# Finer signalling of the per-tile magnitude and zero-flag steps between ScalarE and VectorE in the states phase

A Trainium2 kernel in raw Bass, reviewed for correctness before it was run.

## The reference

~~~python
import numpy as np
import jax
import jax.numpy as jnp
def _softmax(x, axis=-1):
    return jax.nn.softmax(x, axis=axis)
def _gelu(x):
    return jax.nn.gelu(x, approximate=True)
def _silu(x):
    return jax.nn.silu(x)
def _sigmoid(x):
    return jax.nn.sigmoid(x)
def _layernorm(x, axis=-1, eps=1e-5):
    m = jnp.mean(x, axis=axis, keepdims=True)
    v = jnp.var(x, axis=axis, keepdims=True)
    return (x - m) / jnp.sqrt(v + eps)
def _scatter_add(tgt, idx, src, axis=0):
    return tgt.at[idx].add(src)
def _segment_sum(src, seg, n):
    return jax.ops.segment_sum(src, seg, n)
kernel_name = 'mk_dlrm_tower_d1_rec_c0a25e'
def setup_inputs(seed: int = 0):
    np.random.seed(seed)
    _w = jnp.asarray
    def _rec_inputs():
        import jax
        import jax.numpy as jnp
        _tk = jax.random.key(seed)
        ids = jnp.stack([jax.random.randint(jax.random.fold_in(_tk, 200 + f), (1024,), 0, v, jnp.int32) for f, v in enumerate([1000000, 10000, 10000, 100000])], axis=1)
        tbl_0 = 0.05 * jax.random.normal(jax.random.fold_in(_tk, 500 + 0), (1000000, 4), jnp.float32)
        tbl_1 = 0.05 * jax.random.normal(jax.random.fold_in(_tk, 500 + 1), (10000, 4), jnp.float32)
        tbl_2 = 0.05 * jax.random.normal(jax.random.fold_in(_tk, 500 + 2), (10000, 4), jnp.float32)
        tbl_3 = 0.05 * jax.random.normal(jax.random.fold_in(_tk, 500 + 3), (100000, 4), jnp.float32)
        _rk = jax.random.fold_in(_tk, 7)
        r_x = 7.22013e-05 + 1.00017 * jax.random.normal(jax.random.fold_in(_rk, 101), (1024, 2048), jnp.float32)
        W_top1 = 0.0197642 * jax.random.normal(jax.random.fold_in(_tk, 801), (2560, 512), jnp.float32)
        W_top2 = 0.0441942 * jax.random.normal(jax.random.fold_in(_tk, 802), (512, 256), jnp.float32)
        W_top3 = 0.0625 * jax.random.normal(jax.random.fold_in(_tk, 803), (256, 1), jnp.float32)
        b_top1 = jnp.zeros((512,), jnp.float32)
        b_top2 = jnp.zeros((256,), jnp.float32)
        return r_x, ids, tbl_0, tbl_1, tbl_2, tbl_3, W_top1, b_top1, W_top2, b_top2, W_top3
    r_x, ids, tbl_0, tbl_1, tbl_2, tbl_3, W_top1, b_top1, W_top2, b_top2, W_top3 = _rec_inputs()
    def _L0_rec_setup():
        import jax, jax.numpy as jnp
        import numpy as np
        B, IN, HID, D, N, OUT = (4096, 2048, 2048, 512, 4, 512)
        H = 8
        HD = D // H
        def _ln(x, g, b):
            m = x.mean(-1, keepdims=True)
            v = ((x - m) ** 2).mean(-1, keepdims=True)
            return (x - m) / jnp.sqrt(v + 1e-05) * g + b
        key = jax.random.key(seed)
        ks = jax.random.split(key, 32)
        def nrm(k, shape, scale=0.02):
            return jax.random.normal(k, shape, jnp.float32) * scale
        inp = {}
        inp['x'] = jax.random.normal(ks[0], (B, IN), jnp.float32)
        inp['strength'] = jax.random.uniform(ks[1], (B, N, N), jnp.float32)
        for t, i in (('er', 2), ('ei', 4)):
            inp[t + '_W1'] = nrm(ks[i], (HID, IN))
            inp[t + '_b1'] = jnp.zeros((HID,), jnp.float32)
            inp[t + '_g1'] = jnp.ones((HID,), jnp.float32)
            inp[t + '_be1'] = jnp.zeros((HID,), jnp.float32)
            inp[t + '_W2'] = nrm(ks[i + 1], (N * D, HID))
            inp[t + '_b2'] = jnp.zeros((N * D,), jnp.float32)
        names = ['Wq_r', 'Wq_i', 'Wk_r', 'Wk_i', 'Wv_r', 'Wv_i', 'Wo_r', 'Wo_i']
        for j, nm in enumerate(names):
            inp[nm] = nrm(ks[6 + j], (D, D))
            inp['b' + nm[1:]] = jnp.zeros((D,), jnp.float32)
        inp['int_Wr'] = jnp.tile(jnp.eye(D, dtype=jnp.float32)[None], (N, 1, 1))
        inp['int_Wi'] = jnp.zeros((N, D, D), jnp.float32)
        inp['meas_Mr'] = nrm(ks[20], (OUT, D), 1.0 / np.sqrt(D))
        inp['meas_Mi'] = nrm(ks[21], (OUT, D), 1.0 / np.sqrt(D))
        inp['post_W'] = nrm(ks[22], (OUT, OUT))
        inp['post_b'] = jnp.zeros((OUT,), jnp.float32)
        inp['post_g'] = jnp.ones((OUT,), jnp.float32)
        inp['post_be'] = jnp.zeros((OUT,), jnp.float32)
        return inp
    _L0_rec_all = _L0_rec_setup()
    _L0_rec_in = {k: v for k, v in _L0_rec_all.items() if k in ('er_W1', 'er_b1', 'er_g1', 'er_be1', 'er_W2', 'er_b2', 'ei_W1', 'ei_b1', 'ei_g1', 'ei_be1', 'ei_W2', 'ei_b2', 'Wq_r', 'bq_r', 'Wq_i', 'bq_i', 'Wk_r', 'bk_r', 'Wk_i', 'bk_i', 'Wv_r', 'bv_r', 'Wv_i', 'bv_i', 'Wo_r', 'bo_r', 'Wo_i', 'bo_i', 'int_Wr', 'int_Wi', 'meas_Mr', 'meas_Mi', 'post_W', 'post_b', 'post_g', 'post_be', )}
    del _L0_rec_all
    return {
        "r_x": r_x,
        "ids": ids,
        "tbl_0": tbl_0,
        "tbl_1": tbl_1,
        "tbl_2": tbl_2,
        "tbl_3": tbl_3,
        "W_top1": W_top1,
        "b_top1": b_top1,
        "W_top2": W_top2,
        "b_top2": b_top2,
        "W_top3": W_top3,
        "L0_rec_er_W1": _L0_rec_in["er_W1"],
        "L0_rec_er_b1": _L0_rec_in["er_b1"],
        "L0_rec_er_g1": _L0_rec_in["er_g1"],
        "L0_rec_er_be1": _L0_rec_in["er_be1"],
        "L0_rec_er_W2": _L0_rec_in["er_W2"],
        "L0_rec_er_b2": _L0_rec_in["er_b2"],
        "L0_rec_ei_W1": _L0_rec_in["ei_W1"],
        "L0_rec_ei_b1": _L0_rec_in["ei_b1"],
        "L0_rec_ei_g1": _L0_rec_in["ei_g1"],
        "L0_rec_ei_be1": _L0_rec_in["ei_be1"],
        "L0_rec_ei_W2": _L0_rec_in["ei_W2"],
        "L0_rec_ei_b2": _L0_rec_in["ei_b2"],
        "L0_rec_Wq_r": _L0_rec_in["Wq_r"],
        "L0_rec_bq_r": _L0_rec_in["bq_r"],
        "L0_rec_Wq_i": _L0_rec_in["Wq_i"],
        "L0_rec_bq_i": _L0_rec_in["bq_i"],
        "L0_rec_Wk_r": _L0_rec_in["Wk_r"],
        "L0_rec_bk_r": _L0_rec_in["bk_r"],
        "L0_rec_Wk_i": _L0_rec_in["Wk_i"],
        "L0_rec_bk_i": _L0_rec_in["bk_i"],
        "L0_rec_Wv_r": _L0_rec_in["Wv_r"],
        "L0_rec_bv_r": _L0_rec_in["bv_r"],
        "L0_rec_Wv_i": _L0_rec_in["Wv_i"],
        "L0_rec_bv_i": _L0_rec_in["bv_i"],
        "L0_rec_Wo_r": _L0_rec_in["Wo_r"],
        "L0_rec_bo_r": _L0_rec_in["bo_r"],
        "L0_rec_Wo_i": _L0_rec_in["Wo_i"],
        "L0_rec_bo_i": _L0_rec_in["bo_i"],
        "L0_rec_int_Wr": _L0_rec_in["int_Wr"],
        "L0_rec_int_Wi": _L0_rec_in["int_Wi"],
        "L0_rec_meas_Mr": _L0_rec_in["meas_Mr"],
        "L0_rec_meas_Mi": _L0_rec_in["meas_Mi"],
        "L0_rec_post_W": _L0_rec_in["post_W"],
        "L0_rec_post_b": _L0_rec_in["post_b"],
        "L0_rec_post_g": _L0_rec_in["post_g"],
        "L0_rec_post_be": _L0_rec_in["post_be"],
    }
def reference(r_x, ids, tbl_0, tbl_1, tbl_2, tbl_3, W_top1, b_top1, W_top2, b_top2, W_top3, L0_rec_er_W1, L0_rec_er_b1, L0_rec_er_g1, L0_rec_er_be1, L0_rec_er_W2, L0_rec_er_b2, L0_rec_ei_W1, L0_rec_ei_b1, L0_rec_ei_g1, L0_rec_ei_be1, L0_rec_ei_W2, L0_rec_ei_b2, L0_rec_Wq_r, L0_rec_bq_r, L0_rec_Wq_i, L0_rec_bq_i, L0_rec_Wk_r, L0_rec_bk_r, L0_rec_Wk_i, L0_rec_bk_i, L0_rec_Wv_r, L0_rec_bv_r, L0_rec_Wv_i, L0_rec_bv_i, L0_rec_Wo_r, L0_rec_bo_r, L0_rec_Wo_i, L0_rec_bo_i, L0_rec_int_Wr, L0_rec_int_Wi, L0_rec_meas_Mr, L0_rec_meas_Mi, L0_rec_post_W, L0_rec_post_b, L0_rec_post_g, L0_rec_post_be):
    import jax
    import jax.numpy as jnp
    def _L0_rec_ref(x, strength, er_W1, er_b1, er_g1, er_be1, er_W2, er_b2, ei_W1, ei_b1, ei_g1, ei_be1, ei_W2, ei_b2, Wq_r, bq_r, Wq_i, bq_i, Wk_r, bk_r, Wk_i, bk_i, Wv_r, bv_r, Wv_i, bv_i, Wo_r, bo_r, Wo_i, bo_i, int_Wr, int_Wi, meas_Mr, meas_Mi, post_W, post_b, post_g, post_be):
        import jax, jax.numpy as jnp
        import numpy as np
        B, IN, HID, D, N, OUT = (4096, 2048, 2048, 512, 4, 512)
        H = 8
        HD = D // H
        def _ln(x, g, b):
            m = x.mean(-1, keepdims=True)
            v = ((x - m) ** 2).mean(-1, keepdims=True)
            return (x - m) / jnp.sqrt(v + 1e-05) * g + b
        Bsz = x.shape[0]
        def enc(W1, b1, g, be, W2, b2):
            h = jax.nn.gelu(_ln(x @ W1.T + b1, g, be), approximate=False)
            return (h @ W2.T + b2).reshape(Bsz, N, D)
        sr = enc(er_W1, er_b1, er_g1, er_be1, er_W2, er_b2)
        si = enc(ei_W1, ei_b1, ei_g1, ei_be1, ei_W2, ei_b2)
        def heads(t):
            return t.reshape(Bsz, N, H, HD).transpose(0, 2, 1, 3)
        qr = heads(sr @ Wq_r.T + bq_r)
        qi = heads(si @ Wq_i.T + bq_i)
        kr = heads(sr @ Wk_r.T + bk_r)
        ki = heads(si @ Wk_i.T + bk_i)
        vr = heads(sr @ Wv_r.T + bv_r)
        vi = heads(si @ Wv_i.T + bv_i)
        ar = jnp.einsum('bhnd,bhmd->bhnm', qr, kr) + jnp.einsum('bhnd,bhmd->bhnm', qi, ki)
        ai = jnp.einsum('bhnd,bhmd->bhnm', qi, kr) - jnp.einsum('bhnd,bhmd->bhnm', qr, ki)
        mag = jnp.sqrt(ar ** 2 + ai ** 2 + 1e-08) * HD ** (-0.5)
        w = jax.nn.softmax(mag, axis=-1)
        out_r = jnp.einsum('bhnm,bhmd->bhnd', w, vr).transpose(0, 2, 1, 3).reshape(Bsz, N, D)
        out_i = jnp.einsum('bhnm,bhmd->bhnd', w, vi).transpose(0, 2, 1, 3).reshape(Bsz, N, D)
        attn_r = out_r @ Wo_r.T + bo_r
        attn_i = out_i @ Wo_i.T + bo_i
        R = jnp.einsum('bnd,ned->bne', attn_r, int_Wr) - jnp.einsum('bnd,ned->bne', attn_i, int_Wi)
        I = jnp.einsum('bnd,ned->bne', attn_r, int_Wi) + jnp.einsum('bnd,ned->bne', attn_i, int_Wr)
        Ri, Ii = (R[:, :, None, :], I[:, :, None, :])
        Rj, Ij = (R[:, None, :, :], I[:, None, :, :])
        phase = jnp.arctan2(Ii * Rj - Ri * Ij, Ri * Rj + Ii * Ij)
        f = jnp.cos(phase) * strength[..., None]
        sup_r = jnp.einsum('bijd,bjd->bd', f, R)
        sup_i = jnp.einsum('bijd,bjd->bd', f, I)
        norm = jnp.sqrt(jnp.sum(sup_r ** 2 + sup_i ** 2, axis=-1, keepdims=True) + 1e-08)
        sup_r = sup_r / norm
        sup_i = sup_i / norm
        mr = sup_r @ meas_Mr.T - sup_i @ meas_Mi.T
        mi = sup_r @ meas_Mi.T + sup_i @ meas_Mr.T
        amp = jnp.sqrt(mr ** 2 + mi ** 2)
        out = jax.nn.gelu(_ln(amp @ post_W.T + post_b, post_g, post_be), approximate=False)
        return out
    e = jnp.stack([tbl_0[ids[:, 0]], tbl_1[ids[:, 1]], tbl_2[ids[:, 2]], tbl_3[ids[:, 3]]], axis=1)
    z = _L0_rec_ref(r_x, e, L0_rec_er_W1, L0_rec_er_b1, L0_rec_er_g1, L0_rec_er_be1, L0_rec_er_W2, L0_rec_er_b2, L0_rec_ei_W1, L0_rec_ei_b1, L0_rec_ei_g1, L0_rec_ei_be1, L0_rec_ei_W2, L0_rec_ei_b2, L0_rec_Wq_r, L0_rec_bq_r, L0_rec_Wq_i, L0_rec_bq_i, L0_rec_Wk_r, L0_rec_bk_r, L0_rec_Wk_i, L0_rec_bk_i, L0_rec_Wv_r, L0_rec_bv_r, L0_rec_Wv_i, L0_rec_bv_i, L0_rec_Wo_r, L0_rec_bo_r, L0_rec_Wo_i, L0_rec_bo_i, L0_rec_int_Wr, L0_rec_int_Wi, L0_rec_meas_Mr, L0_rec_meas_Mi, L0_rec_post_W, L0_rec_post_b, L0_rec_post_g, L0_rec_post_be)
    z = z.reshape(z.shape[0], -1)
    h = jnp.concatenate([z, r_x], axis=1)
    h = jnp.maximum(h @ W_top1 + b_top1, 0.0)
    h = jnp.maximum(h @ W_top2 + b_top2, 0.0)
    y = h @ W_top3
    return y
_drawn_inputs = setup_inputs
def setup_inputs(seed=0):
    import zlib
    import numpy as np
    out = dict(_drawn_inputs(seed))
    spreads = {'b_top1': (0.0, 0.1),
     'b_top2': (0.0, 0.1),
     'L0_rec_er_b1': (0.0, 0.8),
     'L0_rec_er_g1': (1.0, 0.6),
     'L0_rec_er_be1': (0.0, 0.8),
     'L0_rec_er_b2': (0.0, 0.8),
     'L0_rec_ei_b1': (0.0, 0.8),
     'L0_rec_ei_g1': (1.0, 0.6),
     'L0_rec_ei_be1': (0.0, 0.8),
     'L0_rec_ei_b2': (0.0, 0.8),
     'L0_rec_bq_r': (0.0, 0.8),
     'L0_rec_bq_i': (0.0, 0.8),
     'L0_rec_bk_r': (0.0, 0.8),
     'L0_rec_bk_i': (0.0, 0.8),
     'L0_rec_bv_r': (0.0, 0.1),
     'L0_rec_bv_i': (0.0, 0.1),
     'L0_rec_bo_r': (0.0, 0.1),
     'L0_rec_bo_i': (0.0, 0.1),
     'L0_rec_int_Wi': (0.0, 0.1),
     'L0_rec_post_b': (0.0, 0.1),
     'L0_rec_post_g': (1.0, 0.2),
     'L0_rec_post_be': (0.0, 0.1)}
    factors = {'L0_rec_Wq_r': 8.0, 'L0_rec_Wq_i': 8.0, 'L0_rec_Wk_r': 8.0, 'L0_rec_Wk_i': 8.0}
    for name, (base, spread) in spreads.items():
        noise = np.random.default_rng([zlib.crc32(name.encode()), seed]).standard_normal(out[name].shape)
        drawn = base * np.exp(spread * noise) if base else spread * noise
        out[name] = jnp.asarray(drawn.astype(out[name].dtype))
    for name, factor in factors.items():
        out[name] = (out[name] * factor).astype(out[name].dtype)
    return out
~~~

## The kernel before

This version passed the check below.

Parts that the change does not touch are left out, as marked.

~~~python
from contextlib import ExitStack
import concourse.bass as bass
import concourse.mybir as mybir
F32 = mybir.dt.float32
F32R = mybir.dt.float32r
BF16 = mybir.dt.bfloat16
U32 = mybir.dt.uint32
ACT = mybir.ActivationFunctionType
ALU = mybir.AluOpType
AX = mybir.AxisListType
P = 128
TOK = 1024
IN, HID, D, N, OUT = 2048, 2048, 512, 4, 512
H = 8
HD = D // H
TOP1, TOP2 = 512, 256
LN_EPS = 1e-5
TINY = 1e-8
W = 512
TT = TOK // P
BT = 64
GB = P // N
KI = IN // P
KD = D // P
CHUNKS_A = 2 * HID // W + 1
MT = N * D // P
RAW = 4
SPL = 4
COL_B2 = 4 * KI
COL_BC = 4 * KI + 2 * MT
COL_PG = COL_BC + 8 * KD
COL_PBE = COL_PG + KD
COL_BVH = COL_PBE + KD
NCOL = COL_BVH + H
PC_ATT, PC_INT, PC_TOP = 0, 8 * KD, 8 * KD + 2 * N * KD
N_TOP = 2 * KD + KD + KD + KD // 2
NPIECE = PC_TOP + N_TOP
# ... lines 38 to 41 left out
class Stage:
    def __init__(self, nc, tag):
        self.nc, self.tag, self.ctx, self.sems = nc, tag, ExitStack(), []
    def sb(self, name, shape, dt=F32):
        return self.ctx.enter_context(self.nc.sbuf_tensor(f"{self.tag}_{name}", shape, dt))
    def sem(self, name):
        made = self.ctx.enter_context(self.nc.semaphore(f"{self.tag}_{name}"))
        self.sems.append(made)
        return made
def phase_first_layers(nc, g):
    s = Stage(nc, "a")
    XRAW = 4
    with s.ctx:
# ... lines 55 to 59 left out
        wlo = s.sb("wlo", [P, SPL, W], F32R)
        bias = s.sb("bias", [P, CHUNKS_A * W])
        hst = s.sb("hst", [P, TT, W])
        zeroed = s.sem("zeroed")
# ... lines 64 to 80 left out
        def _(sp):
# ... lines 82 to 84 left out
            for k in range(KI):
                load_w(0, k)
                if k == KI // 2:
                    sp.dma_start(g.cols[:, :], g.cols_in).then_inc(cols_in, 16)
                    sp.dma_start(bias[:, :], g.row1.rearrange("c n -> (c n)").partition_broadcast(P)).then_inc(bias_in, 16)
            with sp.Fori(1, CHUNKS_A) as c:
                for k in range(KI):
# ... lines 92 to 134 left out
        def _(dve):
# ... lines 136 to 139 left out
            def evacuate(c):
                for t in range(TT):
                    dve.wait_ge(bank_full, c * TT + (t + 1))
                    dve.wait_ge(stored[t], c * 16)
                    dve.wait_ge(stats_done, c * TT)
                    dve.tensor_tensor(hst[:, t, :], g.ps[:, t, :], bias[:, bass.ts(c, W)],
                                      ALU.add).then_inc(bank_read, 1)
                for t in range(TT):
# ... lines 148 to 156 left out
            AHEAD = 3
# ... lines 158 to 170 left out
        def _(pe):
            pe.sem_inc(w_used, SPL)
            pe.sem_inc(bank_read, TT)
            with pe.Fori(0, CHUNKS_A) as c:
                for k in range(KI):
                    pe.wait_ge(x_split, k + 1)
                    pe.wait_ge(w_split, c * KI + (RAW + k + 1))
                    for t in range(TT):
                        if k == 0:
                            pe.wait_ge(bank_read, c * TT + (t + 1))
                        m = split3(pe.matmul, g.ps[:, t, :], xhi[:, k, t * P:(t + 1) * P], xlo[:, k, t * P:(t + 1) * P],
                                   whi[:, k % SPL, :], wlo[:, k % SPL, :], k == 0, k == KI - 1)
                        if k == KI - 1 and t < TT - 1:
                            m.then_inc(bank_full, 1)
                    if k < KI - 1:
# ... lines 186 to 188 left out
def phase_second_layers(nc, g):
    s = Stage(nc, "b")
    CH, ST = 8, 8
    HW = 256
    AHEAD = 3
    with s.ctx:
# ... lines 195 to 265 left out
        def _(act):
# ... lines 267 to 271 left out
            def s_high(br, c):
                for b in range(4):
# ... lines 274 to 277 left out
                    act.activation(shi[:, b // 2, :, b % 2, :], acc[b].rearrange("p (g b) -> p g b", b=GB), ACT.Identity,
                                   bias=b2[:, b % 2:b % 2 + 1]).then_inc(s_hi, 1)
            def gain_shift(br, x, k):
                i = (2 * br + x) * KI + k
                return g.cols[:, i:i + 1]
            act.wait_ge(mv_done, 2 * TT)
            act.activation(rstd[:, :], mv[:, :, 1], ACT.Sqrt, bias=g.eps_ln[:, :]).then_inc(std_done, 1)
            for br in range(2):
                for j in range(ST):
                    w_high(br * CH, j)
                    for k in (2 * j, 2 * j + 1):
# ... lines 289 to 292 left out
                        act.activation(gf[:, k % 2, :], g.ps[:, 2 * (k % 2):2 * (k % 2) + 2, :].rearrange("p a n -> p (a n)"),
                                       ACT.Gelu, bias=gain_shift(br, 1, k),
                                       scale=gain_shift(br, 0, k)).then_inc(gelu_done, 1)
                        act.wait_ge(gelu_done, br * KI + (2 + k + 1))
# ... lines 297 to 421 left out
def phase_states(nc, g):
    s = Stage(nc, "s")
    NB = TOK // BT
    C = N * BT
    NG = BT // GB
    GH = NG * 2
    NP = 8 * KD
    TR = 8
    M_Q, M_K, M_V, M_O = 0, 2, 4, 6
    LAST_B = NB - 1
    LAST = TT - 1
    LEAST = 1e-34
    FLOOR = 2e-38
    WEIGHED = {(0, 1): 0, (0, 2): 1, (0, 3): 1, (1, 2): 2, (1, 3): 2, (2, 3): 2}
    STEPS = 2 + 6 + 2 * 6 + 3 + sum(WEIGHED.values())
    W_MR, W_MI, W_POST, W_T1, W_T2 = 0, KD, 2 * KD, 3 * KD, 4 * KD
    with s.ctx:
        whi = s.sb("whi", [P, NP, W], F32R)
        with nc.sbuf_tensor("s_wraw", [P, NP, W], F32) as wraw:
# ... lines 441 to 443 left out
        emb = s.sb("emb", [P, TT, N * N])
        k01 = s.sb("k01", [P, 2])
        turns = ExitStack()
        def sb_t(name, shape, dt=F32):
            return turns.enter_context(nc.sbuf_tensor(f"t_{name}", shape, dt))
# ... lines 449 to 456 left out
        mg2 = sb_t("mg2", [P, KD, GH, N])
        tmag = sb_t("mag", [P, KD, GH, N])
        top = sb_t("top", [P, KD, GH])
        dif = sb_t("dif", [P, KD, GH, N])
# ... lines 461 to 468 left out
        with nc.sbuf_tensor("s_axng", [P, 12, W], F32R) as axng:
            ax = axng[:, 0:8, :].rearrange("p (b v) (k x) -> p b v k x", b=2, k=KD)
            ng = axng[:, 8:12, :].rearrange("p (b h) (k x) -> p b h k x", b=2, k=KD)
        ef = s.sb("ef", [P, 12, W])
        sqi = s.sb("sqi", [P, 2, W])
        mag = s.sb("mag", [P, N, W])
        inv = s.sb("inv", [P, N, W])
        cs = s.sb("cs", [P, 2, N, W])
# ... lines 477 to 496 left out
        rhi, rlo = whi[:, 26, :], wlo[:, 26, :]
        z = sqi[:, 0, :]
        yt, yj = sqi[:, 1, 0:TOP2], sqi[:, 1, TOP2:]
        def turned(t, x):
            w = 18 + 3 * (t % 2) + x
# ... lines 502 to 539 left out
        summed = s.sem("summed")
        mag_done = s.sem("mag_done")
        seeded = s.sem("seeded")
        newton = s.sem("newton")
# ... lines 544 to 593 left out
        K_PARTS = ((0, 0, 0, 1), (0, 1, 1, 1), (1, 0, 1, 1), (1, 1, 0, -1))
# ... lines 595 to 607 left out
        def last(b):
            return isinstance(b, int) and b == LAST_B
        def pm(b, m):
            return (b_pm, b_q, b_k[:, 0, :], b_k[:, 1, :])[m] if last(b) else b_pm
        B_SUP, B_M, B_POST, B_TOP1, B_TOP2 = 0, 2, 4, 5, 6
        def zeroth(t):
            return isinstance(t, int) and t == 0
        def done_units(t, n):
            return t * N + (N + n + 1)
# ... lines 617 to 735 left out
        def _(pool):
            def fold(t):
# ... lines 738 to 741 left out
                pool.tensor_tensor(sup[:, :, :], cs[:, :, 2, :], cs[:, :, 3, :], ALU.add).then_inc(folded, 1)
            pool.memset(k01[:, 0:1], FLOOR).then_inc(k_made, 1)
            pool.memset(k01[:, 1:2], 1.0).then_inc(k_made, 1)
            pool.wait_ge(ids_in, 16)
            for t in range(TT):
# ... lines 747 to 756 left out
        def _(act):
            def q_evac(b, m):
# ... lines 759 to 761 left out
                for e in range(2):
                    for h in range(2):
                        ins = act.activation(qs[half(e), m % 2, h, :], b_q[half(h), e * C:(e + 1) * C], ACT.Identity,
                                             bias=bcol(M_Q + e, m, half(h)))
                    ins.then_inc(q_read, 1)
            def t_square(b, m):
# ... lines 768 to 775 left out
                    act.wait_ge(mixed, b * 4 + (m - 1))
                act.activation(ptl[:, m % 2, :], pm(b, m), ACT.Copy).then_inc(pt_read, 1)
            def o_high(b, m):
                act.wait_ge(mixed, b * 4 + (m + 1))
                if not isinstance(b, int) or b >= 1:
                    act.wait_ge(wo_full, b * 4)
                for e in range(2):
                    for h in range(2):
                        x = COL_BVH + 2 * m + h
                        ins = act.activation(ohi[half(h), m, e, :], pm(b, m)[half(e), h * C:(h + 1) * C], ACT.Identity,
                                             bias=g.cols[half(e), x:x + 1])
                    ins.then_inc(o_hi, 1)
            def v_evac(b, i):
                act.wait_ge(v_full, b * 4 + (i + 1))
                if not isinstance(b, int) or b >= 1:
                    act.wait_ge(mixed, b * 4)
                act.activation(v[:, i % 2, :, i // 2, :], b_val[i].rearrange("p (h d) -> p h d", h=H),
                               ACT.Copy).then_inc(v_read, 1)
            def t_magnitude(b):
                act.wait_ge(picked, b * 4 + 4)
                if not isinstance(b, int) or b >= 1:
                    act.wait_ge(dif_done, b)
                act.activation(tmag[:, :, :, :], mg2[:, :, :, :], ACT.Sqrt, scale=1.0 / HD,
                               bias=g.tiny_hd[:, :]).then_inc(t_mag_done, 1)
            def exponent(b):
                act.wait_ge(dif_done, b + 1)
                if not isinstance(b, int) or b >= 1:
                    act.wait_ge(pd_made, b * 4)
                act.activation(ex[:, :, :, :], dif[:, :, :, :], ACT.Exp).then_inc(exp_done, 1)
            def t_high(b, m):
                act.wait_ge(wo_full, b * 4 + (m + 1))
                act.wait_ge(a_stored[m % 2], b * 128 + 64 * (m // 2 + 1))
                for e in range(2):
                    act.activation(by_state(thi[:, m % 2, e, :]), by_group(b_vo[:, m % 2, e * C:(e + 1) * C]), ACT.Identity,
                                   bias=bcol(M_O + e, m)).then_inc(t_hi, 1)
            def pieces(i0, i1):
                for i in range(i0, i1):
                    act.wait_ge(w_loaded[i % TR], 16 * (i // TR + 1))
                    act.activation(whi[:, i % NP, :], wraw[:, i % NP, :], ACT.Copy).then_inc(w_hi, 1)
            def block_body(b, first):
                q_evac(b, 0)
                for m in range(1, KD):
                    q_evac(b, m)
                    if not first:
                        pt_evac(b - 1, m - 1)
                    t_square(b, m - 1)
                    if not first:
                        o_high(b - 1, m - 1)
                    if first and m == 1:
                        pieces(M_V * KD, M_O * KD)
                    if first and m == 3:
                        pieces(M_O * KD, NP)
                if not first:
                    pt_evac(b - 1, KD - 1)
                t_square(b, KD - 1)
                if not first:
                    o_high(b - 1, KD - 1)
                for i in range(4):
                    v_evac(b, i)
                t_magnitude(b)
                if not first and not last(b):
                    t_high(b - 1, 0)
                exponent(b)
                if not first and not last(b):
                    for m in range(1, KD):
                        t_high(b - 1, m)
            pieces(0, M_V * KD)
            blocks(act, block_body)
            block_body(LAST_B, False)
            def negate(t, n):
                act.wait_ge(a_loaded[n % 2], t * 64 + (n // 2) * 32 + 32)
                if not zeroth(t) or n >= 2:
                    act.wait_ge(multiplied, t * 8 + (2 * n - 2))
                for h in range(2):
                    act.activation(ng[:, n % 2, h, :, :], f32(ax[:, n % 2, 2 + h, :, :]), ACT.Copy,
                                   scale=-1.0).then_inc(negated, 1)
            def squares(t, n):
                act.wait_ge(multiplied, t * 8 + (2 * n + 2))
                if n >= 2:
                    act.wait_ge(newton, t * 2 + 1)
                elif not zeroth(t):
                    act.wait_ge(newton, t * 2)
                act.activation(sqr[:, n % 2, :], g.ps[:, 2 * n, :], ACT.Square).then_inc(squared, 1)
                act.activation(sqi[:, n % 2, :], g.ps[:, 2 * n + 1, :], ACT.Square).then_inc(squared, 1)
            def lengths(t, h):
                n = slice(2 * h, 2 * h + 2)
                act.wait_ge(summed, t * 2 + (h + 1))
                act.activation(sqr[:, :, :], sqi[:, :, :], ACT.Abs_reciprocal_sqrt, bias=k01[:, 0:1]).then_inc(seeded, 1)
                if not zeroth(t):
                    act.wait_ge(rescaled, t * 3 - (1 - h))
                act.activation(mag[:, n, :], sqi[:, :, :], ACT.Sqrt, bias=k01[:, 0:1])
                act.activation(zero[:, n, :], sqi[:, :, :], ACT.Relu, scale=-1.0 / LEAST, bias=k01[:, 1:2]).then_inc(mag_done, 1)
            def strengths(t):
                if zeroth(t):
                    act.wait_ge(emb_in, 16 * TT * N)
                else:
                    act.wait_ge(rescaled, t * 3)
                act.activation(st[:, :], emb[:, bass.ds(t, 1), :].rearrange("p o x -> p (o x)"), ACT.Copy).then_inc(st_in, 1)
            def begin(t, i, j):
                act.wait_ge(st_in, t + 1)
                act.wait_ge(p_made, t * 3 + j)
                act.wait_ge(unit, done_units(t, j))
                for a, b in ((i, j), (j, i)) if j == 1 else ((i, j),):
                    act.activation(inv[:, b, :], p_of(i, j), ACT.Identity, scale=st[:, a * N + b:a * N + b + 1],
                                   bias=st[:, b * N + b:b * N + b + 1]).then_inc(w_begun, 1)
            def length(t):
                act.wait_ge(folded, t * 2 + 2)
                if isinstance(t, int) and t == LAST:
                    junk = cs[:, 0, 0:2, :]
                else:
                    junk = sqi[:, :, :]
                    act.wait_ge(newton, t * 2 + 4)
                act.activation(junk, sup[:, :, :], ACT.Square, accum_out=nrm[:, 0:1]).then_inc(len_done, 1)
                act.wait_ge(len_done, t * 2 + 1)
                act.activation(nrm[:, 1:2], nrm[:, 0:1], ACT.Sqrt, bias=g.tiny[:, :]).then_inc(len_done, 1)
            def scale(t):
                act.wait_ge(len_inv, t + 1)
                act.activation(sup[:, :, :], sup[:, :, :], ACT.Copy, scale=nrm[:, 2:3]).then_inc(scaled, 1)
            def body(t, first):
                squares(t, 0)
                negate(t, 3)
                squares(t, 1)
                lengths(t, 0)
                negate(t + 1, 0)
                squares(t, 2)
                squares(t, 3)
                lengths(t, 1)
                strengths(t)
                negate(t + 1, 1)
                begin(t, 0, 1)
                if not first:
                    length(t - 1)
                begin(t, 0, 2)
                negate(t + 1, 2)
                if not first:
                    scale(t - 1)
                begin(t, 0, 3)
            def sup_high(t):
                for x, sign in ((0, 1), (1, 1), (1, -1)):
                    act.wait_ge(s_turned, t * 2 + x + 1)
                    if t >= 2:
                        act.wait_ge(measured, 2 * (t - 1))
                    hi = turned(t, x if sign > 0 else 2)[0]
                    act.activation(hi, g.ps[:, B_SUP + x, :], ACT.Copy, scale=float(sign)).then_inc(s_hi, 1)
            def square_m(t, part):
                act.wait_ge(measured, 2 * t + part + 1)
                if t >= 1:
                    act.wait_ge(m_summed, t)
                act.activation(sqm[:, part, :], g.ps[:, B_M + part, :], ACT.Square).then_inc(m_squared, 1)
            def amplitude(t):
                act.wait_ge(m_summed, t + 1)
                act.activation(amp, amp, ACT.Sqrt).then_inc(amp_done, 1)
            def amp_high(t):
                act.wait_ge(a_turned, t + 1)
                if t >= 1:
                    act.wait_ge(posted, t)
                act.activation(ahi, g.ps[:, B_POST, :], ACT.Copy).then_inc(a_hi, 1)
            def deviation(t):
                act.wait_ge(u_step, t * 3 + 2)
                act.activation(usd[:, 0:1], umv[:, 1:2], ACT.Sqrt, bias=g.eps_ln[:, :]).then_inc(sd_done, 1)
            def gelu(t):
                act.wait_ge(z_turned, t + 1)
                if t >= 1:
                    act.wait_ge(z_split, t)
                else:
                    act.wait_ge(newton, 2 * TT)
                for k in range(KD):
                    act.activation(z[:, k * P:(k + 1) * P], g.ps[:, B_TOP1, k * P:(k + 1) * P], ACT.Gelu,
                                   bias=g.cols[:, COL_PBE + k:COL_PBE + k + 1],
                                   scale=g.cols[:, COL_PG + k:COL_PG + k + 1]).then_inc(z_done, 1)
                act.wait_ge(z_done, t * KD + KD)
                if t >= 1:
                    act.wait_ge(top1, t)
                act.activation(zhi, z, ACT.Copy).then_inc(z_hi, 1)
            def relu(t):
                act.wait_ge(r_turned, t + 1)
                if t >= 1:
                    act.wait_ge(top2, t)
                act.activation(rhi, g.ps[:, B_TOP2, :], ACT.Relu).then_inc(r_hi, 1)
            t_high(LAST_B - 1, 0)
            t_high(LAST_B - 1, 1)
# ... lines 957 to 1028 left out
        def _(dve):
# ... lines 1030 to 1059 left out
                dve.wait_ge(top_done, b + 1)
                dve.tensor_tensor(dif[:, :, :, :].rearrange("p k g n -> p (k g) n"),
                                  tmag[:, :, :, :].rearrange("p k g n -> p (k g) n"),
                                  top[:, :, :].rearrange("p k g -> p (k g)").unsqueeze(2).to_broadcast([P, KD * GH, N]),
                                  ALU.subtract).then_inc(dif_done, 1)
            def total(b):
                dve.wait_ge(exp_done, b + 1)
                dve.tensor_reduce(tot[:, :, :].rearrange("p k g -> p (k g)"),
                                  ex[:, :, :, :].rearrange("p k g n -> p (k g) n"), AX.X, ALU.add).then_inc(tot_done, 1)
                dve.wait_ge(tot_done, b + 1)
                if not isinstance(b, int) or b >= 1:
                    dve.wait_ge(pd_made, b * 4)
                dve.reciprocal(tinv[:, :, :].rearrange("p k g -> p (k g)"),
                               tot[:, :, :].rearrange("p k g -> p (k g)")).then_inc(inv_done, 1)
            def spread(b, m):
                dve.wait_ge(inv_done, b + 1)
                if not isinstance(b, int) or 4 * b + m >= 1:
                    dve.wait_ge(p_turned, b * 4 + m)
                for x in range(GH):
                    ins = dve.scalar_tensor_tensor(
                        out=pd[:, x, :, :], in0=ex[:, m, x, :].unsqueeze(2).to_broadcast([P, N, GB]),
                        scalar=tinv[:, m, x:x + 1], in1=g.mask[:, :, :], op0=ALU.mult, op1=ALU.mult)
                ins.then_inc(pd_made, 1)
            def o_low(b, m):
                dve.wait_ge(o_hi, b * 8 + (2 * m + 2))
                for e in range(2):
                    for h in range(2):
                        ins = dve.scalar_tensor_tensor(
                            out=olo[half(h), m, e, :], in0=pm(b, m)[half(e), h * C:(h + 1) * C],
                            scalar=bcol(M_V + e, m, half(h)), in1=ohi[half(h), m, e, :].bitcast(F32),
                            op0=ALU.add, op1=ALU.subtract)
                    ins.then_inc(o_split, 1)
            def t_low(b, m):
                dve.wait_ge(a_stored[m % 2], b * 128 + 64 * (m // 2 + 1))
                dve.wait_ge(t_hi, b * 8 + (2 * m + 2))
                for e in range(2):
                    for gr in range(NG):
                        ins = dve.scalar_tensor_tensor(
                            out=by_state(tlo[:, m % 2, e, :])[:, gr], in0=by_group(b_vo[:, m % 2, e * C:(e + 1) * C])[:, gr],
                            scalar=bcol(M_O + e, m), in1=by_state(thi[:, m % 2, e, :].bitcast(F32))[:, gr],
                            op0=ALU.add, op1=ALU.subtract)
                    ins.then_inc(t_split, 1)
            def pieces(i0, i1):
                for i in range(i0, i1):
                    dve.wait_ge(w_hi, i + 1)
                    dve.tensor_tensor(wlo[:, i % NP, :], wraw[:, i % NP, :], f32(whi[:, i % NP, :]),
                                      ALU.subtract).then_inc(w_split, 1)
            def block_body(b, first):
                k_evac(b, 0)
                for m in range(1, KD):
                    if not first:
                        spread(b - 1, m)
                    k_evac(b, m)
                    if not first:
                        o_low(b - 1, m - 1)
                    pick(b, m - 1)
                    if first and m == 1:
                        pieces(M_V * KD, M_O * KD)
                    if first and m == 3:
                        pieces(M_O * KD, NP)
                pick(b, KD - 1)
                if not first:
                    o_low(b - 1, KD - 1)
                shift(b)
                if not first and not last(b):
                    t_low(b - 1, 0)
                total(b)
                spread(b, 0)
                if not first and not last(b):
                    for m in range(1, KD):
                        t_low(b - 1, m)
            pieces(0, M_V * KD)
            blocks(dve, block_body)
            block_body(LAST_B, False)
            def inverse_length(b):
                dve.wait_ge(len_done, b * 2 + 2)
                dve.reciprocal(nrm[:, 2:3], nrm[:, 1:2]).then_inc(len_inv, 1)
            class Tile:
                def __init__(self, t, first):
                    self.t, self.first, self.done = t, first, 0
                def link(self, ins):
                    ins.then_inc(chain, 1)
                    self.done += 1
                    dve.wait_ge(chain, self.t * STEPS + self.done)
                def add_squares(self, h):
                    dve.wait_ge(squared, self.t * 8 + (4 * h + 4))
                    dve.tensor_tensor(sqi[:, :, :], sqr[:, :, :], sqi[:, :, :], ALU.add).then_inc(summed, 1)
                def refine(self, h):
                    n = slice(2 * h, 2 * h + 2)
                    dve.wait_ge(seeded, self.t * 2 + (h + 1))
                    dve.wait_ge(mag_done, self.t * 2 + (h + 1))
                    if h == 0 and not self.first:
                        dve.wait_ge(weighed, self.t)
                    self.link(dve.scalar_tensor_tensor(out=sqi[:, :, :], in0=mag[:, n, :], scalar=-1.0, in1=sqr[:, :, :],
                                                       op0=ALU.mult, op1=ALU.mult))
                    dve.scalar_tensor_tensor(out=inv[:, n, :], in0=sqi[:, :, :], scalar=2.0, in1=sqr[:, :, :],
                                             op0=ALU.add, op1=ALU.mult).then_inc(newton, 1)
                    dve.wait_ge(newton, self.t * 2 + (h + 1))
                def unit_vector(self, n):
                    if not self.first and n in (0, 2):
                        dve.wait_ge(folded, self.t * 2 - (1 - n // 2))
                    dve.tensor_tensor(cs[:, :, n, :], g.ps[:, 2 * n:2 * n + 2, :],
                                      inv[:, n, :].unsqueeze(1).to_broadcast([P, 2, W]), ALU.mult).then_inc(unit, 1)
                def pair(self, i, j):
                    t, p = self.t, p_of(i, j)
                    self.link(dve.tensor_tensor(zz[:, :], zero[:, i, :], zero[:, j, :], ALU.add))
                    dve.wait_ge(unit, done_units(t, j))
                    if (i, j) != (0, 1):
                        dve.wait_ge(w_begun, t * N + (j if i == 0 else 4))
                    elif not self.first:
                        dve.wait_ge(w_begun, t * N)
                    self.link(dve.tensor_tensor(tt[:, :, :], cs[:, :, i, :], cs[:, :, j, :], ALU.mult))
                    self.link(dve.tensor_tensor(p, p, tt[:, 1, :], ALU.add))
                    ins = dve.tensor_tensor(p, p, zz[:, :], ALU.add)
                    if i == 0:
                        ins.then_inc(p_made, 1)
                        dve.wait_ge(p_made, t * 3 + j)
                    else:
                        self.link(ins)
                def weigh(self, i, j, a, b):
                    dve.wait_ge(st_in, self.t + 1)
                    self.link(dve.scalar_tensor_tensor(out=inv[:, b, :], in0=p_of(i, j),
                                                       scalar=st[:, a * N + b:a * N + b + 1],
                                                       in1=inv[:, b, :], op0=ALU.mult, op1=ALU.add))
                def rescale(self, n0, n1):
                    n = slice(n0, n1)
                    dve.tensor_tensor(inv[:, n, :], inv[:, n, :], mag[:, n, :], ALU.mult).then_inc(rescaled, 1)
                def units(self):
                    self.refine(0)
                    self.unit_vector(0)
                    self.unit_vector(1)
                    self.add_squares(1)
                def pairs_02(self):
                    self.pair(0, 2)
                    dve.wait_ge(w_begun, self.t * N + 2)
                    self.weigh(0, 2, 2, 0)
                def pairs_03(self):
                    self.pair(0, 3)
                    self.weigh(0, 3, 3, 0)
                    self.rescale(0, 1)
                def pairs_12(self):
                    self.pair(1, 2)
                    dve.wait_ge(w_begun, self.t * N + 3)
                    self.weigh(1, 2, 2, 1)
                    self.weigh(1, 2, 1, 2)
                def pairs_13(self):
                    self.pair(1, 3)
                    self.weigh(1, 3, 3, 1)
                    self.weigh(1, 3, 1, 3)
                    self.rescale(1, 2)
                def pairs_23(self):
                    self.pair(2, 3)
                    self.weigh(2, 3, 3, 2)
                    self.weigh(2, 3, 2, 3)
                    self.rescale(2, 4)
                def product(self):
                    dve.wait_ge(rescaled, self.t * 3 + 3)
                    dve.tensor_tensor(cs[:, :, :, :], cs[:, :, :, :], inv[:, :, :].unsqueeze(1).to_broadcast([P, 2, N, W]),
                                      ALU.mult).then_inc(weighed, 1)
                    dve.wait_ge(weighed, self.t + 1)
                    dve.tensor_tensor(cs[:, :, 2:4, :], cs[:, :, 0:2, :], cs[:, :, 2:4, :], ALU.add).then_inc(folded, 1)
                    assert self.done == STEPS
            def body(t, first):
                tile = Tile(t, first)
                if first:
                    tile.add_squares(0)
                tile.units()
                tile.pair(0, 1)
                tile.refine(1)
                tile.unit_vector(2)
                tile.unit_vector(3)
                tile.pairs_02()
                if not first:
                    inverse_length(t - 1)
                tile.pairs_03()
                tile.pairs_12()
                tile.pairs_13()
                tile.pairs_23()
                Tile(t + 1, False).add_squares(0)
                tile.product()
            def sup_low(t):
                for x, sign in ((0, 1), (1, 1), (1, -1)):
                    hi, lo = turned(t, x if sign > 0 else 2)
                    dve.wait_ge(s_hi, t * 3 + (1 if x == 0 else 3))
                    if sign > 0:
                        ins = dve.tensor_tensor(lo, g.ps[:, B_SUP + x, :], f32(hi), ALU.subtract)
                    else:
                        ins = dve.scalar_tensor_tensor(out=lo, in0=g.ps[:, B_SUP + x, :], scalar=-1.0, in1=f32(hi),
                                                       op0=ALU.mult, op1=ALU.subtract)
                    ins.then_inc(s_split, 1)
            def sum_m(t):
                dve.wait_ge(m_squared, t * 2 + 2)
                if t >= 1:
                    dve.wait_ge(a_turned, t)
                dve.tensor_tensor(amp, sqm[:, 0, :], sqm[:, 1, :], ALU.add).then_inc(m_summed, 1)
            def amp_low(t):
# ... lines 1256 to 1358 left out
        def _(pe):
            def project(b, m, i):
# ... lines 1361 to 1364 left out
                elif not isinstance(b, int) or 4 * b + m >= 2:
                    for h in range(2):
                        pe.wait_ge(k_read[h], b * 4 + (m - 1))
                if m == 0 and not (isinstance(b, int) and b == 0):
                    pe.wait_ge(v_read, b * 4 - (1 - i))
                out = b_q if i == 0 else b_k[:, m % 2, :]
# ... lines 1371 to 1407 left out
            def t_turn(b, m):
                pe.wait_ge(pd_made, b * 4 + (m + 1))
                if last(b) and m >= 1:
                    pe.wait_ge(v_read, b * 4 + 4)
                elif not isinstance(b, int) or 4 * b + m >= 1:
# ... lines 1413 to 1445 left out
            def block_body(b, first):
# ... lines 1447 to 1464 left out
                values(b, 3)
                if not first and not last(b):
                    for m in range(KD):
                        project_out(b - 1, m)
# ... lines 1469 to 1492 left out
            def vectors(t, n, first):
                pe.wait_ge(a_loaded[n % 2], t * 64 + (n // 2) * 32 + 32)
                pe.wait_ge(unit, t * N + (n + 1))
                if first and n == N - 1:
                    pe.wait_ge(t_split, NB * 8)
                for part in range(2):
                    for x in range(2):
                        if part == 0 and x == 1:
                            pe.wait_ge(negated, t * 8 + (2 * n + 2))
                        for k in range(KD):
                            w = (2 * n + (x if part == 0 else 1 - x)) * KD + k
                            if part == 0 and first:
                                pe.wait_ge(w_split, NP + w + 1)
                            a = ax[:, n % 2, :, k, :]
                            hi, lo = ((a[:, 0], a[:, 1]), (ng[:, n % 2, 0, k, :], ng[:, n % 2, 1, k, :]) if part == 0
                                      else (a[:, 2], a[:, 3]))[x]
                            mm = split3(pe.matmul, g.ps[:, 2 * n + part, :], hi, lo, whi[:, w, :], wlo[:, w, :],
                                        x == 0 and k == 0, x == 1 and k == KD - 1)
                    mm.then_inc(multiplied, 1)
            def turn_sup(t):
# ... lines 1513 to 1521 left out
            def measure(t, part):
# ... lines 1523 to 1528 left out
                for i, (x, w) in enumerate(((0, W_MR), (2, W_MI)) if part == 0 else ((0, W_MI), (1, W_MR))):
                    hi, lo = turned(t, x)
                    for k in range(KD):
                        c = slice(k * P, (k + 1) * P)
                        mm = split3(pe.matmul, g.ps[:, B_M + part, :], hi[:, c], lo[:, c], whi[:, w + k, :], wlo[:, w + k, :],
                                    i == 0 and k == 0, i == 1 and k == KD - 1)
                mm.then_inc(measured, 1)
            def turn(src, bank, done):
# ... lines 1537 to 1608 left out
def build(nc, g):
    with ExitStack() as ctx:
        g.ps = ctx.enter_context(nc.psum_tensor("banks", [P, 8, W], F32))
        g.cols = ctx.enter_context(nc.sbuf_tensor("cols", [P, NCOL], F32))
        g.ident = ctx.enter_context(nc.sbuf_tensor("ident", [P, P], F32))
        g.mask = ctx.enter_context(nc.sbuf_tensor("mask", [P, N, GB], F32))
        g.eps_ln = ctx.enter_context(nc.sbuf_tensor("eps_ln", [P, 1], F32))
        g.tiny = ctx.enter_context(nc.sbuf_tensor("tiny", [P, 1], F32))
        g.none = ctx.enter_context(nc.sbuf_tensor("none", [P, 1], F32))
        g.tiny_hd = ctx.enter_context(nc.sbuf_tensor("tiny_hd", [P, 1], F32))
        with nc.sbuf_tensor("stats", [P, CHUNKS_A * TT, 6], F32) as g.stats:
# ... lines 1620 to 1660 left out
def program(nc, arrays):
    def tensor(name):
        v = arrays[name]
        return nc.dram_tensor(name, v.shape, mybir.dt.from_np(v.dtype), kind="ExternalInput").ap()
# ... lines 1665 to 1669 left out
    g.out = nc.dram_tensor("out", (TOK, 1), F32, kind="ExternalOutput").ap()
    g.h_scr = nc.dram_tensor("h_scr", (CHUNKS_A, TT, P, W), F32, kind="Internal").ap()
    g.s_scr = nc.dram_tensor("s_scr", (2, 2, TOK // GB, P, KD, N, GB), F32, kind="Internal").ap()
    g.a_scr = nc.dram_tensor("a_scr", (TOK // BT, N, P, 4, KD, BT), F32, kind="Internal").ap()
    g.sup_scr = nc.dram_tensor("sup_scr", (TT, P, 2, D), F32, kind="Internal").ap()
# ... lines 1675 to 1685 left out
~~~

## The change

For each half tile, ScalarE derives a reciprocal-root seed, a magnitude and a zero flag from the summed squares, and VectorE refines the seed with a Newton step. The change signals the magnitude and the zero flag separately on `mag_done`, so that the Newton step can start as soon as the magnitude is ready. The zero flag is first needed by the pair products, so its wait moves into `pair`. This takes one ScalarE pass over 1024 columns off VectorE's critical path, twice per tile.

~~~diff
--- before.py
+++ after.py
@@ -862,9 +862,9 @@
                 act.wait_ge(summed, t * 2 + (h + 1))
                 act.activation(sqr[:, :, :], sqi[:, :, :], ACT.Abs_reciprocal_sqrt, bias=k01[:, 0:1]).then_inc(seeded, 1)
                 if not zeroth(t):
                     act.wait_ge(rescaled, t * 3 - (1 - h))
-                act.activation(mag[:, n, :], sqi[:, :, :], ACT.Sqrt, bias=k01[:, 0:1])
+                act.activation(mag[:, n, :], sqi[:, :, :], ACT.Sqrt, bias=k01[:, 0:1]).then_inc(mag_done, 1)
                 act.activation(zero[:, n, :], sqi[:, :, :], ACT.Relu, scale=-1.0 / LEAST, bias=k01[:, 1:2]).then_inc(mag_done, 1)
             def strengths(t):
                 if zeroth(t):
                     act.wait_ge(emb_in, 16 * TT * N)
@@ -1146,9 +1146,9 @@
                     dve.tensor_tensor(sqi[:, :, :], sqr[:, :, :], sqi[:, :, :], ALU.add).then_inc(summed, 1)
                 def refine(self, h):
                     n = slice(2 * h, 2 * h + 2)
                     dve.wait_ge(seeded, self.t * 2 + (h + 1))
-                    dve.wait_ge(mag_done, self.t * 2 + (h + 1))
+                    dve.wait_ge(mag_done, self.t * 4 + (2 * h + 1))
                     if h == 0 and not self.first:
                         dve.wait_ge(weighed, self.t)
                     self.link(dve.scalar_tensor_tensor(out=sqi[:, :, :], in0=mag[:, n, :], scalar=-1.0, in1=sqr[:, :, :],
                                                        op0=ALU.mult, op1=ALU.mult))
@@ -1161,8 +1161,10 @@
                     dve.tensor_tensor(cs[:, :, n, :], g.ps[:, 2 * n:2 * n + 2, :],
                                       inv[:, n, :].unsqueeze(1).to_broadcast([P, 2, W]), ALU.mult).then_inc(unit, 1)
                 def pair(self, i, j):
                     t, p = self.t, p_of(i, j)
+                    if i == 0 and j < 3:
+                        dve.wait_ge(mag_done, t * 4 + 2 * j)
                     self.link(dve.tensor_tensor(zz[:, :], zero[:, i, :], zero[:, j, :], ALU.add))
                     dve.wait_ge(unit, done_units(t, j))
                     if (i, j) != (0, 1):
                         dve.wait_ge(w_begun, t * N + (j if i == 0 else 4))
~~~

## The check

The check is the build for the chip, then a run in the instruction-level simulator with its race detector on. The run must end, and the outputs must be finite and agree with the reference within bounds. The ways it can end:

A. it passes
B. a data race: two accesses to the same memory (SBUF, PSUM or DRAM) that nothing orders, a PSUM bank conflict among them
C. a semaphore race: a wait that different increments can meet, or an increment or clear that is not ordered with a wait and can change what the wait sees
D. deadlock or hang: instructions wait on each other for ever, whether the build finds the cycle, the simulator stops, or the run times out
E. NaN or inf turns up in an output or on the way
F. wrong values: finite, but they differ from the reference by more than the check allows
G. a read of memory that was never written or still holds another tile's data, or an access out of bounds
H. the build refuses the kernel: no space, an operand or instruction that the hardware rules do not allow, or a check of the builder such as low-precision accumulation
I. the chip stops the program with an error

## The review, before the run

**Counts on `mag_done`.** The semaphore now gains two per `lengths` call and four per tile, all from ScalarE in program order. For h=0 of tile t, Sqrt brings it to 4t+1 and Relu to 4t+2. For h=1 they bring it to 4t+3 and 4t+4. `refine` waits for `self.t * 4 + (2 * h + 1)`, which is 4t+1 or 4t+3, exactly the Sqrt. `pair` waits for `t * 4 + 2 * j`, which is 4t+2 for (0,1) and 4t+4 for (0,2), exactly the Relu of each half. Over eight tiles the count ends at 32. One engine makes every increment, so no wait can be met by the wrong one.

**`mag`.** Sqrt writes it and `refine` reads it behind the first increment, so this is safe. Overwriting it for the next tile is still held by `act.wait_ge(rescaled, t * 3 - (1 - h))`.

**`zero`.** Relu writes it and only `pair` reads it. Pair (0,1) needs entries 0 and 1, covered by 4t+2. Pair (0,2) waits for 4t+4, which also covers (0,3), (1,2), (1,3) and (2,3) later in the same VectorE stream. For reuse at h=0, `rescaled` ≥ 3t-1 follows `rescale(1, 2)` of the previous tile, after the last pair that reads entries 0 and 1. At h=1, 3t follows `rescale(2, 4)`. Both are safe.

**`sqr`.** The seed is written under `seeded`, which `refine` still waits for. `squares(t, 2)` waits for `newton` ≥ 2t+1 before overwriting it. This is safe.

**`sqi`, the place of least trust.** Three ScalarE instructions in `lengths` read `sqi[:, :, :]`: the seed, the Sqrt and the Relu. The last is `act.activation(zero[:, n, :], sqi[:, :, :], ACT.Relu, ...)`. The first instruction of `refine` writes the same buffer: `scalar_tensor_tensor(out=sqi[:, :, :], in0=mag[:, n, :], ...)`.

In the old code the single increment sat on the Relu, so, besides `zero` being ready for `pair`, the wait on `mag_done` protected two things: `mag` being ready, and `sqi` no longer being read. The new wait covers only the first.

Work it for t=0, h=0. ScalarE finishes Sqrt and `mag_done` becomes 1. `refine(0)` has `seeded` ≥ 1 and `mag_done` ≥ 1, and on the first tile it skips `weighed`. VectorE begins writing `sqi`. ScalarE is meanwhile starting the Relu over the same 1024 columns per partition.

The ACTIVATE cost on the Trainium skill's "ScalarE: Activation LUTs" page puts that Relu near 280 + 0.833·1024 ≈ 1130 ns with its pointer bias. The two overlap for most of that time.

No other wait closes this. `seeded` is incremented before the Sqrt, `weighed` belongs to VectorE itself, and `chain` is VectorE only. The new wait for 4t+2 in `pair(0, 1)` comes after `refine(0)` has already written `sqi`. For h=1, `refine(1)` waits for 4t+3 while the Relu is 4t+4; the wait for 4t+4 comes later, in `pair(0, 2)`. The same hole recurs in both halves of all eight tiles.

If VectorE overtakes, the Relu reads the negative Newton product and flags a nonzero vector as zero. ScalarE has a head start and a faster clock, so the values may often come out right. The two accesses are unordered all the same, and the race detector should report that before any comparison.

**Deadlock.** Every new wait is weaker than or later than the old one, and the Relu waits for nothing from the `refine` of its own half. No cycle appears.

**Build and numerics.** Each activation carries one increment. Shapes, dtypes and PSUM banks are unchanged, as is the arithmetic.

A 2%, B 93%, C 2%, D 0.5%, E 0.5%, F 1%, G 0.5%, H 0.3%, I 0.2%

Forecast: B

## The result

The version failed with a data race.

~~~text
RaceCondition: Single-core race (core 0)
WRITE(s_sqi) without proper synchronization with prior op READ(s_sqi) which is Activation instruction #1424, but this WRITE is only synchronized with Activation instructions through #1423.
Prior Instruction I-5747 : ACT Activation out=[dt.bfloat16@s_zero_set:[[2048, 128], [1, 1024]]] in=[dt.float32@s_sqi_set:[[1024, 128], [1, 1024]], dt.float32@s_k01_set+1:[[2, 128], [1, 1]], -10000000000000001000000000000000000, 0] func=ActivationFunctionType.Relu  update:S[s_mag_done]++1
Current Instruction I-7064 : DVE TensorScalarPtr wait:S[s_mag_done]>=1 out=[dt.float32@s_sqi_set:[[1024, 128], [1, 1024]]] in=[dt.float32@s_mag_set:[[2048, 128], [1, 1024]], -1, dt.float32@s_sqr_set:[[1024, 128], [1, 1024]]] op0=AluOpType.mult reverse0=False op1=AluOpType.mult reverse1=False apply_transpose=False is_tensor_scalar_addr=False is_scalar_tensor_tensor=True is_tensor_tensor_scan=False negate_second_output=False  update:S[s_chain]++1
~~~

## The repair

A later version passed the same check. Against the failing version:

~~~diff
--- before.py
+++ after.py
@@ -846,20 +846,22 @@
                 act.wait_ge(a_loaded[n % 2], t * 64 + (n // 2) * 32 + 32)
                 if not zeroth(t) or n >= 2:
                     act.wait_ge(multiplied, t * 8 + (2 * n - 2))
                 for h in range(2):
                     act.activation(ng[:, n % 2, h, :, :], f32(ax[:, n % 2, 2 + h, :, :]), ACT.Copy,
                                    scale=-1.0).then_inc(negated, 1)
             def squares(t, n):
                 act.wait_ge(multiplied, t * 8 + (2 * n + 2))
                 if n >= 2:
+                    act.wait_ge(mag_done, t * 4 + 2)
                     act.wait_ge(newton, t * 2 + 1)
                 elif not zeroth(t):
+                    act.wait_ge(mag_done, t * 4)
                     act.wait_ge(newton, t * 2)
                 act.activation(sqr[:, n % 2, :], g.ps[:, 2 * n, :], ACT.Square).then_inc(squared, 1)
                 act.activation(sqi[:, n % 2, :], g.ps[:, 2 * n + 1, :], ACT.Square).then_inc(squared, 1)
             def lengths(t, h):
                 n = slice(2 * h, 2 * h + 2)
                 act.wait_ge(summed, t * 2 + (h + 1))
                 act.activation(sqr[:, :, :], sqi[:, :, :], ACT.Abs_reciprocal_sqrt, bias=k01[:, 0:1]).then_inc(seeded, 1)
                 if not zeroth(t):
                     act.wait_ge(rescaled, t * 3 - (1 - h))
@@ -878,18 +880,19 @@
                 for a, b in ((i, j), (j, i)) if j == 1 else ((i, j),):
                     act.activation(inv[:, b, :], p_of(i, j), ACT.Identity, scale=st[:, a * N + b:a * N + b + 1],
                                    bias=st[:, b * N + b:b * N + b + 1]).then_inc(w_begun, 1)
             def length(t):
                 act.wait_ge(folded, t * 2 + 2)
                 if isinstance(t, int) and t == LAST:
                     junk = cs[:, 0, 0:2, :]
                 else:
                     junk = sqi[:, :, :]
+                    act.wait_ge(mag_done, t * 4 + 8)
                     act.wait_ge(newton, t * 2 + 4)
                 act.activation(junk, sup[:, :, :], ACT.Square, accum_out=nrm[:, 0:1]).then_inc(len_done, 1)
                 act.wait_ge(len_done, t * 2 + 1)
                 act.activation(nrm[:, 1:2], nrm[:, 0:1], ACT.Sqrt, bias=g.tiny[:, :]).then_inc(len_done, 1)
             def scale(t):
                 act.wait_ge(len_inv, t + 1)
                 act.activation(sup[:, :, :], sup[:, :, :], ACT.Copy, scale=nrm[:, 2:3]).then_inc(scaled, 1)
             def body(t, first):
                 squares(t, 0)
@@ -1144,21 +1147,21 @@
                 def add_squares(self, h):
                     dve.wait_ge(squared, self.t * 8 + (4 * h + 4))
                     dve.tensor_tensor(sqi[:, :, :], sqr[:, :, :], sqi[:, :, :], ALU.add).then_inc(summed, 1)
                 def refine(self, h):
                     n = slice(2 * h, 2 * h + 2)
                     dve.wait_ge(seeded, self.t * 2 + (h + 1))
                     dve.wait_ge(mag_done, self.t * 4 + (2 * h + 1))
                     if h == 0 and not self.first:
                         dve.wait_ge(weighed, self.t)
-                    self.link(dve.scalar_tensor_tensor(out=sqi[:, :, :], in0=mag[:, n, :], scalar=-1.0, in1=sqr[:, :, :],
+                    self.link(dve.scalar_tensor_tensor(out=inv[:, n, :], in0=mag[:, n, :], scalar=-1.0, in1=sqr[:, :, :],
                                                        op0=ALU.mult, op1=ALU.mult))
-                    dve.scalar_tensor_tensor(out=inv[:, n, :], in0=sqi[:, :, :], scalar=2.0, in1=sqr[:, :, :],
+                    dve.scalar_tensor_tensor(out=inv[:, n, :], in0=inv[:, n, :], scalar=2.0, in1=sqr[:, :, :],
                                              op0=ALU.add, op1=ALU.mult).then_inc(newton, 1)
                     dve.wait_ge(newton, self.t * 2 + (h + 1))
                 def unit_vector(self, n):
                     if not self.first and n in (0, 2):
                         dve.wait_ge(folded, self.t * 2 - (1 - n // 2))
                     dve.tensor_tensor(cs[:, :, n, :], g.ps[:, 2 * n:2 * n + 2, :],
                                       inv[:, n, :].unsqueeze(1).to_broadcast([P, 2, W]), ALU.mult).then_inc(unit, 1)
                 def pair(self, i, j):
                     t, p = self.t, p_of(i, j)
~~~

## Which parts matter

Each of these was run through the same check:

- only the part of the repair at lines 855 to 857 (from `act.wait_ge(newton, t * 2 + 1)`) of the failing version: failed with a data race, as before
- only the part of the repair at lines 887 to 887 (from `act.wait_ge(newton, t * 2 + 4)`) of the failing version: failed with a data race, as before
- only the part of the repair at lines 1153 to 1155 (from `self.link(dve.scalar_tensor_tensor(out=sqi[:, :, :], in0=mag[:, n, :],`) of the failing version: failed with a data race, as before
- the repair without its part at lines 855 to 857 (from `act.wait_ge(newton, t * 2 + 1)`) of the failing version: failed with a data race, as before
- the repair without its part at lines 887 to 887 (from `act.wait_ge(newton, t * 2 + 4)`) of the failing version: passed the check
- the repair without its part at lines 1153 to 1155 (from `self.link(dve.scalar_tensor_tensor(out=sqi[:, :, :], in0=mag[:, n, :],`) of the failing version: failed with a data race, as before

## Why

The fault is the pairing of a moved increment with a buffer that has two uses. In `lengths`, ScalarE reads `sqi` three times: for the seed, for the Sqrt into `mag`, and for the Relu into `zero`. Before the change, `mag_done` rose only on the Relu. The wait in `refine` therefore meant both that `mag` was ready and that the last read of `sqi` was over.

The change lets the Sqrt raise `mag_done` too, and `refine` waits for `self.t * 4 + (2 * h + 1)`, which is the Sqrt. The first instruction of `refine` has `out=sqi[:, :, :]`.

The message is this pair. The VectorE write waits for `S[s_mag_done]>=1`, and 4t + 2h + 1 = 1 only for t = 0, h = 0. That value is supplied by the ScalarE instruction just before the Relu, so the write is synchronised "through #1423" while the Relu that reads `s_sqi` is #1424. `seeded` is raised earlier still, and `weighed` is skipped on the first tile. The new wait for 4t + 2 stands in `pair(0, 1)`, after the write.

The same move cut a second ordering. `squares(t, 2)` and `squares(t, 3)` on ScalarE overwrite `sqi`, and besides `multiplied`, which does not stand behind this Relu in the code shown, they waited for `newton` ≥ 2t+1. In the old code, `newton` came from a `refine` that had waited for the Relu, so it implied the Relu was done. After the change it implies the Sqrt but not the Relu.

Two parts of the repair remove the fault:

- **Lines 1153 to 1155** send the Newton intermediate to `inv[:, n, :]`, so `refine` no longer writes `sqi`. `inv` was already written by the next instruction under the same waits, and `link` orders the two.
- **Lines 855 to 857** make `squares` wait on `mag_done` directly, 4t + 2 for n ≥ 2, which is the Relu of half 0.

Each part alone failed, and the repair without either failed, so both are needed. The repair without line 887 passed, so those two together suffice.

This is a cure and not a silencing. One conflicting write is gone and the other has an explicit wait, while `refine` still starts after the Sqrt.

Line 887, in `length`, is not needed for the check. The code gives a reason. `strengths(t)` comes after `lengths(t, 1)` on ScalarE, and `begin(t, 0, 1)` waits for `st_in` ≥ t+1 before `length(t - 1)` is reached. If ScalarE completes in order, the Relu of half 1 is then finished. By the same reasoning, the `mag_done` ≥ 4t wait for n < 2 looks implied by the previous tile's `begin`. That line was not run apart from its neighbour.

The messages of the partial runs are not printed beyond "a data race, as before". That the run without lines 855 to 857 stopped on the Relu against a Square into `sqi` is read from the code.

Another repair would keep `sqi` as the intermediate and put the `refine` wait back on the Relu, at 4t + 2h + 2. It restores both orderings but gives up the earlier start. Not run.

## On a chip

The `refine` write is a real hazard on a chip: the engines run independently, and the Trainium skill's architecture overview calls unsynchronised access to the same memory a real hazard. If VectorE overtook the Relu, the zero flag would be computed from the negative Newton product, but ScalarE's head start and faster clock may often hide this, and no run shows wrong values. For the ScalarE Square behind its own Relu, nothing shown says whether a chip would be harmed.

## The review in hindsight

The forecast was right, and the deciding step was to list every reader of `sqi` in `lengths` and set the last one against the first write in `refine`. The value worked for t=0, h=0 (`mag_done` at 1) matches the tool's message, and the skipped `weighed` and the late 4t+2 wait are consistent with it.

One real gap remains. The review says the old wait "protected two things: `mag` being ready, and `sqi` no longer being read", and it treats `refine` as the only writer at risk. `squares` also writes `sqi[:, n % 2, :]`, behind `act.wait_ge(newton, t * 2 + 1)`. The review checked that wait for `sqr` and called it safe, but did not ask what it still said about the Relu's read of `sqi`. Following `newton` back to `refine` and its new wait shows that it no longer covers the Relu. The partial runs show that the waits added in `squares` were needed too; that it is this ordering they restore is read from the code.

## What to carry to other kernels

When a signal is moved to an earlier instruction, list everything the old wait guaranteed: not only the result being ready, but also the end of reads by the instructions now left behind it. Then follow the guarantee onward through every later semaphore that inherited it, because here `newton` silently stopped covering the Relu. Check writes on the same engine too: here the version without the waits added in `squares`, which runs on the same engine as the Relu, failed the check.
